# A change to a kernel

A Trainium2 kernel in raw Bass. Each change is traced through the code before it is run; then its result is given, and at the end why.

## The inputs

From the reference program:

~~~python
kernel_name = 'mk_xattn_ffn_d1_seqx_r4_3c2c3c'
~~~

The reference program's inputs, by name, type and shape:

~~~text
x: float32 [16, 256, 256]
ctx_1024: float32 [16, 256, 256]
L0_xattn_ifgate_w: float32 [16, 768]
L0_xattn_ifgate_b: float32 [16]
L0_xattn_outnorm_w: float32 [256]
L0_ffn_w1_w: float32 [1024, 256]
L0_ffn_w1_s: float32 [1024]
L0_ffn_w2_w: float32 [1024, 256]
L0_ffn_w2_s: float32 [1024]
L0_ffn_h1_w: float32 [1024, 1024]
L0_ffn_h1_s: float32 [1024]
L0_ffn_h2_w: float32 [1024, 1024]
L0_ffn_h2_s: float32 [1024]
L0_ffn_w3_w: float32 [256, 1024]
L0_ffn_w3_s: float32 [256]
~~~

## The kernel

This version passes the check below. Parts that the changes do not touch are left out, as marked.

~~~python
from contextlib import ExitStack
import numpy as np
import concourse.bass as bass
from concourse import mybir
ALU = mybir.AluOpType
ACT = mybir.ActivationFunctionType
AX = mybir.AxisListType
F32 = mybir.dt.float32
F32R = mybir.dt.float32r
BF16 = mybir.dt.bfloat16
I32 = mybir.dt.int32
P = 128
BATCH, SEQ, DIM = 16, 256, 256
HEADS, DH = 8, 32
HID = 1024
TILES = SEQ // P
CH = DIM // P
KH = HID // P
ROWGRP = P // DH
# ... lines 20 to 27 left out
W = 2
PAIRS = BATCH // W
NT = W * SEQ
Q = W * TILES
BH = W * HEADS
UNIT = 1024
# ... lines 34 to 37 left out
UNIT_W3 = UNIT_H2 + KH
UNITS = UNIT_W3 + KH * DIM // UNIT
# ... lines 40 to 47 left out
GATE_COLS = ROW_FLOOR + BH
ROW_LOW = 64
SPLIT_COLS = ROW_LOW + GATE_COLS
# ... lines 51 to 61 left out
def build(nc, x, ctx_tok, ctx_t, gate_w, gate_b, outnorm_w, w_cols, scales, w3_s, out):
    with ExitStack() as stack:
        def sb(name, shape, dt=F32):
            return stack.enter_context(nc.sbuf_tensor(name, shape, dt))
        def sem(name):
            return stack.enter_context(nc.semaphore(name))
        x1_kept = nc.dram_tensor("x1_kept", [PAIRS, P, Q, DIM], F32, kind="Internal").ap()
# ... lines 69 to 77 left out
        h_sq = decay[:, 0:Q * DIM]
        work = sb("work", [P, GELU, NT])
        xs = [sb(f"xs{n}", [P, Q, DIM]) for n in range(2)]
        z = sb("z", [P, Q, DIM])
# ... lines 82 to 94 left out
        z2 = num[:, 0:Q * DIM].rearrange("p (q d) -> p q d", q=Q)
        y_tmp = num[:, 0:Q * DIM].rearrange("p (b n) -> p b n", b=W)
        w3s_b = sb("w3s_b", [P, DIM])
        ident_half = num[:, 672:672 + P // 2].bitcast(BF16)
        future_half = num[:, 736:736 + P // 2].bitcast(BF16)
        gw_plain = w3s_b[:].rearrange("p (c g) -> p c g", g=2 * ROW_FLOOR)
        gain_b = sb("gain_b", [P, DIM])
# ... lines 102 to 118 left out
        ps_f = stack.enter_context(nc.psum_tensor("ps_f", [P, 4, NT], F32))
# ... lines 120 to 190 left out
        s_ecols = sem("s_ecols")
        s_floor = sem("s_floor")
        s_mask = sem("s_mask")
        s_exp = sem("s_exp")
        s_qk = sem("s_qk")
        s_smat = sem("s_smat")
        s_kwt = sem("s_kwt")
        s_st = sem("s_st")
        s_state = sem("s_state")
        s_pv = sem("s_pv")
        s_farmm = sem("s_farmm")
        s_far = sem("s_far")
        s_near = sem("s_near")
        s_num = sem("s_num")
        s_mix = sem("s_mix")
        s_resid = sem("s_resid")
        s_x1kept = sem("s_x1kept")
        s_norm2 = sem("s_norm2")
        s_z2 = sem("s_z2")
        s_z2T = sem("s_z2T")
        s_z2hi = sem("s_z2hi")
        s_z2lo = sem("s_z2lo")
        s_ab = sem("s_ab")
        s_silu = sem("s_silu")
        s_hf = sem("s_hf")
        s_hi1 = sem("s_hi1")
        s_lo1 = sem("s_lo1")
        s_mm = sem("s_mm")
        s_gelu = sem("s_gelu")
        s_hi = sem("s_hi")
        s_lo = sem("s_lo")
        s_ymm = sem("s_ymm")
        s_ysc = sem("s_ysc")
        s_y = sem("s_y")
# ... lines 225 to 230 stand in the diff
        def zT(j):
            return work[:, 0:CH] if first(j) else zT_buf[:]
        def ctxT(j):
            return work[:, CH:2 * CH] if first(j) else ctxT_buf[:]
        def plain(j):
            return j < W
        gate_low = decay[0:GATE_COLS, Q * DIM:Q * DIM + SEQ]
        gate_sum = decay[0:GATE_COLS, Q * DIM + SEQ:Q * DIM + 2 * SEQ]
        f_row = state[0:BH, 0:SEQ]
        m_row = state[0:BH, SEQ:2 * SEQ]
        gate_out = ps_a[:, 2, 0:SEQ]
        rows_out = ps_a[:, 2, SEQ:SEQ + TILES * ROWS]
        FIRST_WEIGHED = (2, 3, 0, 1)
        gained = work[:, CH:2 * CH].rearrange("p c n -> p (c n)")
        mixed = z[:].rearrange("p q d -> p (q d)")
        keys_part = zT_buf[0:GATE_COLS, 0, 0:SEQ]
        CENTRED = (2, 3)
        def gate_of(j):
            return ps_a[:, 3, 0:SEQ] if isinstance(j, int) and j == 1 else gate_out
        def x1_first(q):
            return ps_f[:, q, 0:DIM]
        def x_landed(j):
            return s_xin[j % 2], 16 * (j // 2 + j % 2)
        def spread_out(h):
            return ps_f[:, h // 2, h % 2 * SEQ:(h % 2 + 1) * SEQ]
        def score_out(j, b, rowgrp):
            return ps_f[:, rowgrp] if first(j) and b else ps_a[:, rowgrp]
        def value_out(j, b, t):
            if first(j):
                return (ps_f if b else ps_a)[:, 2 + t, 0:HEADS * DV]
            return ps_a[:, 2 + b, 0:HEADS * DV]
        def resident(i):
            return xs[i % 2] if isinstance(i, int) else xs[0]
        def turn_of(i):
            return 2 * i % 4 if isinstance(i, int) else 0
# ... lines 266 to 293 left out
        def _(sp):
            def load_z(j):
                sp.wait_ge(s_zT, j)
                sp.dma_start(z[:], x[j]).then_inc(s_zin, 16)
            def load_ctxT(j):
                reuse(sp, s_qk, W * j if j > 1 else 0)
                sp.dma_start(ctxT(j), ctx_t[j]).then_inc(s_ctxT[j % 2], 16)
            def load_v(j):
                reuse(sp, s_pv, Q * j)
                reuse(sp, s_kwt, j)
                sp.dma_start(v_aug[:], ctx_tok[j]).then_inc(s_v, 16)
            def load_x(j):
                reuse(sp, s_out, 16 * (j - 1))
                sp.dma_start(xs[j % 2][:], x[j]).then_inc(s_xin[j % 2], 16)
            def keep_rows(j):
                sp.wait_ge(s_scan, SCAN_STEPS * j + 3)
                for b in range(W):
                    reuse(sp, s_mall[b], 16 * (j - 1))
                sp.dma_start(m_rows, m_row).then_inc(s_mst, 16)
            def spread_max(j):
                sp.wait_ge(s_mst, 16 * j)
                sp.wait_ge(s_pv, Q * j)
                if j == 1:
                    sp.wait_ge(s_mixed, 1)
                else:
                    sp.wait_ge(s_mix, MIX_STEPS * (j - 2) + 5)
                for b in range(W):
                    part = slice(b * HEADS, (b + 1) * HEADS)
                    sp.dma_start(decay[:, b * HEADS * SEQ:(b + 1) * HEADS * SEQ].rearrange("p (h t) -> p h t", h=HEADS),
                                 m_rows[part].rearrange("(o h) t -> o h t", o=1).to_broadcast([P, HEADS, SEQ]))\
                      .then_inc(s_mall[b], 16)
            def keep_x1(j):
                sp.wait_ge(s_resid, RESIDUAL_STEPS * (j + 1))
                sp.dma_start(x1_kept[j], xs[j % 2][:]).then_inc(s_x1kept, 16)
            def store(i):
                sp.wait_ge(s_y, W * (i + 1))
                sp.dma_start(out[i], xs[i % 2][:]).then_inc(s_out, 16)
# ... lines 331 to 341 stand in the diff
                else:
                    sp.wait_ge(s_inexact, n - RAW + 1)
                sp.dma_start(raw(n), w_cols[:, n * UNIT:(n + 1) * UNIT]).then_inc(s_raw[n % RAW], 16)
            sp.dma_start(xs[0][:, 0:TILES], x[0][:, 0:TILES]).then_inc(s_x_first[0], 16)
            sp.dma_start(gw_in, gate_w).then_inc(s_gw, 16)
            sp.wait_ge(s_gb0, 1)
            sp.dma_start(gb_in[:], gate_b).then_inc(s_const, 16)
            load_x(1)
            load_ctxT(1)
            load_v(0)
            sp.dma_start(gain_b[:], outnorm_w.to_broadcast([P, DIM])).then_inc(s_gain, 16)
            sp.dma_start(scl[:], scales).then_inc(s_scl, 16)
            keep_rows(1)
            spread_max(1)
            sp.wait_ge(s_gate, 2)
            sp.dma_start(w3s_b[:], w3_s.to_broadcast([P, DIM])).then_inc(s_w3s, 16)
            load_v(1)
            keep_x1(0)
            for i in range(PAIRS):
                j, g = i + 1, i + 2
                if j < PAIRS and j > 1:
                    load_x(j)
                if g < PAIRS:
                    load_z(g)
                    load_ctxT(g)
                    load_v(g)
                if j < PAIRS:
                    keep_x1(j)
                if g < PAIRS:
                    keep_rows(g)
                    spread_max(g)
                if i == PAIRS - 2:
                    for n in range(COMPARED_BEFORE_LAST + RAW):
                        load_raw(n)
                if i == PAIRS - 1:
                    for n in range(COMPARED_BEFORE_LAST + RAW, UNITS):
                        load_raw(n)
                    store_last(i)
                else:
                    store(i)
# ... lines 382 to 387 stand in the diff
                g = PAIRS + i
                sp.wait_ge(s_out, 16 * g)
                sp.sem_inc(s_alone, 1)
                sp.dma_start(xs[0][:], x1_kept[bass.ds(i, 1)].rearrange("b p q d -> (b p) q d")).then_inc(s_x1in, 16)
                for q, u in enumerate(ORDER):
                    if q < STAGE:
                        sp.wait_ge(s_ymm, Q * g)
                    elif q < 2 * STAGE:
                        sp.wait_ge(s_ab, KH * g + (KH // 2 if q < STAGE + 2 else KH))
                    else:
                        sp.wait_ge(s_mm, 2 * KH * g + q - 2 * STAGE + 1)
                    sp.sem_inc(s_alone, 1)
                    sp.dma_start(stage[:, q % STAGE * UNIT:(q % STAGE + 1) * UNIT], w_cols[:, u * UNIT:(u + 1) * UNIT])\
                      .then_inc(s_unit[q % STAGE], 16)
                sp.wait_ge(s_y, W * g + W)
                sp.sem_inc(s_alone, 1)
                sp.dma_start(out[bass.ds(i, 1)].rearrange("b p q d -> (b p) q d"), xs[0][:]).then_inc(s_out, 16)
                sp.wait_ge(s_out, 16 * g + 16)
                sp.sem_inc(s_alone, 1)
            if_general(sp, general_path, flag)
        @block.gpsimd
        def _(pool):
            pool.memset(gb_in[:], 0.0).then_inc(s_gb0, 1)
            def load_weights(loads):
                for n in loads:
                    layer, units = LOADS[n]
                    start = sum(u for _, u in LOADS[:n]) * UNIT
                    part = slice(start, start + units * UNIT)
                    pool.dma_start(wgt[:, part], w_cols[:, part]).then_inc(s_wgt[layer], 16)
            def place_gate_weights():
                pool.wait_ge(s_gw, 16)
                pool.wait_ge(s_gw_plain, 1)
                dst = gw_plain.rearrange("p c (k e) -> p c k e", k=2)[:, :, :, HEADS:2 * HEADS]
                src = gw_in.rearrange("p c (k g) -> p c k g", k=2)
                pool.tensor_copy(dst[:, 0:CH], src[:, 0:CH]).then_inc(s_gw_plain, 1)
                pool.tensor_tensor(dst[:, CH:2 * CH], src[:, CH:2 * CH], src[:, 2 * CH:3 * CH], ALU.add).then_inc(s_gw_plain, 1)
            def split_gate_weights():
                pool.memset(gw_split[:].bitcast(F32), 0.0).then_inc(s_gw_clear, 1)
                pool.tensor_copy(gw[:, 0:CH], gw_in[:, 0:CH]).then_inc(s_gw_whole, 1)
                pool.tensor_tensor(gw[:, CH:2 * CH], gw_in[:, CH:2 * CH], gw_in[:, 2 * CH:3 * CH], ALU.add).then_inc(s_gw_whole, 1)
                pool.wait_ge(s_gw_whole, 2)
                pool.wait_ge(s_gw_clear, 1)
                for k, r0 in enumerate((ROW_G, ROW_FLOOR)):
                    at = slice(HEADS + r0, 2 * HEADS + r0)
                    pool.tensor_copy(gw_split[:, :, at], gw[:, :, k * HEADS:(k + 1) * HEADS]).then_inc(s_gw_split, 1)
                pool.wait_ge(s_gw_split, 2)
                for k, r0 in enumerate((ROW_G, ROW_FLOOR)):
                    at = slice(HEADS + r0, 2 * HEADS + r0)
                    low = slice(ROW_LOW + HEADS + r0, ROW_LOW + 2 * HEADS + r0)
                    pool.tensor_tensor(gw_split[:, :, low], gw[:, :, k * HEADS:(k + 1) * HEADS], gw_split[:, :, at].bitcast(F32),
                                       ALU.subtract).then_inc(s_gw_split, 1)
            def weigh_keys(j):
# ... lines 440 to 442 left out
                for b in range(W):
                    w = e_cols[:, 0, 1, b * HEADS:(b + 1) * HEADS].rearrange("p (h o) -> p h o", o=1).to_broadcast([P, HEADS, DH])
                    last = pool.tensor_tensor(k_wt[:, b], v_aug[:, b * TILES, :, 0:DH], w, ALU.mult)
                last.then_inc(s_kwt, 1)
            def first_gain():
# ... lines 448 to 450 left out
                for q, ready in enumerate((s_near_first, s_num_first, s_near, s_num)):
# ... lines 452 to 456 left out
                    pool.tensor_tensor(dst, src, gain, ALU.mult).then_inc(s_gained, 1)
# ... lines 458 to 487 left out
            pool.tensor_scalar(gain_b[:], gain_b[:], 1.0, None, ALU.add).then_inc(s_gain, 1)
# ... lines 489 to 501 left out
        def _(act):
# ... lines 503 to 548 left out
            def decay_cols(j):
                act.wait_ge(s_cols, j + 1)
                reuse(act, s_num, j)
                for k, r0 in enumerate((ROW_FLOOR, ROW_CHUNK)):
                    last = act.activation(e_cols[:, :, k, :], cols[:, :, r0:r0 + BH], ACT.Exp)
                last.then_inc(s_ecols, 1)
            def decays(j, b):
                for n in range(CH * b, CH * (b + 1)):
                    act.wait_ge(s_mask, MASK_STEPS * j + n + 1)
                    part = decay[:, n * ROWGRP * SEQ:(n + 1) * ROWGRP * SEQ]
                    act.activation(part, part, ACT.Exp, scale=-1.0).then_inc(s_exp, 1)
            def first_decays(c):
                act.wait_ge(s_mask, 2 * c + 2)
                part = decay[:, c * ROWGRP * SEQ:(c + 1) * ROWGRP * SEQ]
                act.activation(part, part, ACT.Exp, scale=-1.0).then_inc(s_exp, 1)
            def masked_decays(bank):
                act.wait_ge(s_spread, HEADS // 2 + bank + 1)
                for h in (2 * bank, 2 * bank + 1):
# ... lines 567 to 570 left out
                if bank % 2:
                    last.then_inc(s_exp, 1)
            def first_near(b, done):
                act.wait_ge(s_pv, TILES * (b + 1))
                near = value_out(0, b, 0)
                act.activation(num[:].rearrange("p (b t e) -> p b t e", b=W, t=TILES)[:, b, 0], near, ACT.Copy).then_inc(done, 1)
# ... lines 577 to 599 left out
            def scale_first():
                act.wait_ge(s_norm_root, 1)
                for n, q in enumerate(CENTRED):
# ... lines 603 to 613 left out
            def silu(i, m):
                bank = (turn_of(i) + 2 * m) % 4
                act.wait_ge(s_ab, KH * i + m + 1)
                act.activation(work[:, m % 2], ps_f[:, bank], ACT.Silu, scale=scl[:, 0, m:m + 1]).then_inc(s_silu, 1)
# ... lines 618 to 620 left out
            def gelu(i, layer, m):
# ... lines 622 to 627 left out
                act.activation(work[:, m % GELU], ps_f[:, (turn_of(i) + m) % 4], ACT.Gelu,
# ... lines 629 to 664 left out
            act.dma_start(xs[0][:, TILES:Q], x[0][:, TILES:Q]).then_inc(s_x_first[1], 16)
# ... lines 666 to 680 left out
            for bank in range(1, HEADS // 2):
                masked_decays(bank)
# ... lines 683 to 704 left out
        def _(dve):
# ... lines 706 to 710 left out
            def rsqrt(chain, base, tile, n):
                v, half, prod, y = (tile[:, k, 0:n] for k in range(4))
                link(chain, base, dve.tensor_scalar(half.bitcast(I32), v.bitcast(I32), 1, None, ALU.logical_shift_right))
                link(chain, base, dve.tensor_scalar(y.bitcast(I32), half.bitcast(I32), -1.0, float(RSQRT_SEED), ALU.mult, ALU.add))
                for _ in range(3):
                    link(chain, base, dve.tensor_tensor(prod, y, y, ALU.mult))
                    link(chain, base, dve.scalar_tensor_tensor(prod, prod, -0.5, v, ALU.mult, ALU.mult))
                    link(chain, base, dve.scalar_tensor_tensor(y, prod, 1.5, y, ALU.add, ALU.mult))
            def newton(tile, n, done=None):
                v, half, prod, y = (tile[:, k, 0:n] for k in range(4))
                link(s_lead, 0, dve.tensor_tensor(prod, y, y, ALU.mult))
                link(s_lead, 0, dve.scalar_tensor_tensor(prod, prod, -0.5, v, ALU.mult, ALU.mult))
                refined = dve.scalar_tensor_tensor(y, prod, 1.5, y, ALU.add, ALU.mult)
                if done is None:
                    link(s_lead, 0, refined)
                else:
                    refined.then_inc(done, 1)
                    dve.wait_ge(done, 1)
            def first_norm_stats(src):
# ... lines 730 to 736 left out
                dve.tensor_scalar(nw[:, 0, 0:Q], mv[:, :, 1], LN_EPS, None, ALU.add).then_inc(s_var, 1)
            def first_norm_apply(root, src, dst, done):
                dve.wait_ge(s_root, root + 1)
                newton(nw, Q)
                for q in range(Q):
                    dve.tensor_scalar(dst[:, q], src[:, q], mv[:, q, 0:1], nw[:, 3, q:q + 1], ALU.subtract, ALU.mult).then_inc(done, 1)
                dve.wait_ge(done, Q)
            def norm_stats(chain, j, src):
# ... lines 745 to 754 left out
                link(chain, base, dve.tensor_scalar(nw[:, 0, 0:Q], mv[:, :, 1], LN_EPS, None, ALU.add))
# ... lines 756 to 758 left out
            def norm_apply(j, src, dst, done):
                for q in range(Q):
                    last = dve.tensor_scalar(dst[:, q], src[:, q], mv[:, q, 0:1], nw[:, 3, q:q + 1], ALU.subtract, ALU.mult)
                last.then_inc(done, 1)
                dve.wait_ge(done, j)
            def norm_1_stats(j):
# ... lines 765 to 768 left out
                norm_stats(s_norm1, j, xs[j] if plain(j) else z)
            def norm_1_apply(j):
                if plain(j):
                    dve.wait_ge(s_zT, j)
                norm_apply(j, xs[j] if plain(j) else z, z, s_z)
# ... lines 774 to 777 left out
            def add_gate_low(j):
                dve.wait_ge(s_gate_low, j - W + 1)
                dve.tensor_tensor(gate_sum, gate_out[0:GATE_COLS], gate_low, ALU.add).then_inc(s_gate_sum, 1)
            def scan_f(j):
# ... lines 782 to 784 left out
                dve.tensor_tensor_scan(f, f, f, 0.0, ALU.add, ALU.max).then_inc(s_scan, 1)
            def shift_g(j):
# ... lines 787 to 790 left out
                dve.scalar_tensor_tensor(g, g, CAP, f, ALU.mult, ALU.add).then_inc(s_scan, 1)
# ... lines 792 to 802 left out
            def offsets(j):
# ... lines 804 to 808 left out
                dve.tensor_scalar(rows[ROW_CHUNK:ROWS, P:SEQ], m[:, P:SEQ], -1.0, c, ALU.mult, ALU.add).then_inc(s_scan, 1)
            def first_masks():
                dve.wait_ge(s_cols, 1)
                for h in range(HEADS):
                    dve.wait_ge(s_spread, h // 2 + 1)
                    for t in range(TILES):
                        row = ROW_G + h
                        last = dve.scalar_tensor_tensor(decay_of(0, h, t), spread_out(h)[:, t * P:(t + 1) * P],
                                                        cols[:, t, row:row + 1], future[:], ALU.subtract, ALU.add)
                    if h % 2:
                        last.then_inc(s_mask, 1)
            def masks(j):
                dve.wait_ge(s_cols, j + 1)
                for b in range(W):
                    dve.wait_ge(s_mall[b], 16 * j)
                    for c in range(CH):
                        for h in range(c * ROWGRP, (c + 1) * ROWGRP):
                            for t in range(TILES):
                                part = decay_of(b, h, t)
                                row = ROW_G + b * HEADS + h
                                last = dve.scalar_tensor_tensor(part, part, cols[:, t, row:row + 1], future[:],
                                                                ALU.subtract, ALU.add)
                        last.then_inc(s_mask, 1)
            def floors(j):
                dve.wait_ge(s_ecols, j + 1)
                e = e_cols[:, :, 0, :].rearrange("p t (b h) -> p b t h", b=W)
                for b in range(W):
                    last = dve.tensor_scalar(floor[:, b], e[:, b], BACKEND_EPS, None, ALU.add)
                last.then_inc(s_floor, 1)
            def weigh_scores(j, b):
                for r in FIRST_WEIGHED if first(j) else range(ROWGRP):
# ... lines 840 to 842 left out
                    dve.scalar_tensor_tensor(s, score_out(j, b, r).rearrange("p (c n) -> p c n", c=CH), SCORE_SCALE, s, ALU.mult, ALU.mult)\
                       .then_inc(s_smat, 1)
            def take_state(j):
# ... lines 846 to 848 left out
                dve.tensor_tensor(state[:].rearrange("p (b n) -> p b n", b=W), ps_a[:, 0:W, 0:HEADS * DV], mask, ALU.mult)\
                   .then_inc(s_state, 1)
            def take_far(j):
# ... lines 852 to 854 left out
                dve.tensor_tensor(far, ps_a[:, 0:W, 0:HEADS * DV].rearrange("p b (h d) -> p b h d", d=DV), u, ALU.mult)\
                   .then_inc(s_far, 1)
            def take_num(j):
# ... lines 858 to 860 left out
                dve.tensor_tensor(dst, ps_a[:, 2:4, 0:HEADS * DV], state[:].rearrange("p (b n) -> p b n", b=W), ALU.add)\
                   .then_inc(s_num, 1)
            def first_num(b):
# ... lines 864 to 869 left out
                dve.tensor_tensor(dst, value_out(0, b, 1), far, ALU.add).then_inc(s_num if b else s_num_first, 1)
                dve.wait_ge(s_num if b else s_num_first, 1)
            def first_reduce(t):
# ... lines 873 to 875 left out
                link(s_lead, 0, dve.tensor_reduce(sums, squares, AX.X, ALU.add))
            def first_residual():
                dve.wait_ge(s_zT, 2)
                for q in range(Q):
                    at = slice(q * HEADS, (q + 1) * HEADS)
                    per_head = den[:, 0, at].rearrange("p (h o) -> p h o", o=1).to_broadcast([P, HEADS, DH])
                    dve.wait_ge(s_gained, q + 1)
                    dve.tensor_tensor(mixed.rearrange("p (n d) -> p n d", d=DH)[:, at], gained.rearrange("p (n d) -> p n d", d=DH)[:, at],
                                      per_head, ALU.mult).then_inc(s_mixed, 1)
            def keep_first_x1(half):
                dve.wait_ge(s_mixed, Q)
                dve.wait_ge(s_x1, Q)
                at = slice(half * TILES, (half + 1) * TILES)
                dve.tensor_tensor(xs[0][:, at], z[:, at], xs[0][:, at], ALU.add).then_inc(s_resid, 1 + half)
            def first_norm_2_stats():
# ... lines 891 to 897 left out
                dve.tensor_scalar(nw[:, 0, 0:Q], mv[:, :, 1], LN_EPS, None, ALU.add).then_inc(s_var, 1)
                dve.tensor_scalar(minus_mean[:], mv[:, :, 0], -1.0, None, ALU.mult).then_inc(s_mean, 1)
            def first_norm_2_apply():
                dve.wait_ge(s_root, 3)
                newton(nw, Q, s_norm_root)
                for q in range(Q):
                    if q not in CENTRED:
                        dve.tensor_scalar(z2[:, q], x1_first(q), mv[:, q, 0:1], nw[:, 3, q:q + 1], ALU.subtract, ALU.mult).then_inc(s_z2_first, 1)
            def first_divide():
# ... lines 907 to 909 left out
                link(s_lead, 0, dve.scalar_tensor_tensor(den[:, 0], total, -1.0, total, ALU.mult, ALU.max))
                dve.scalar_tensor_tensor(den[:, 0], den[:, 0], BACKEND_EPS,
                                         floor[:].rearrange("p b t h -> p (b t h)"), ALU.add, ALU.max).then_inc(s_floored, 1)
                dve.wait_ge(s_floored, 1)
                link(s_lead, 0, dve.reciprocal(den[:, 1], den[:, 0]))
            def first_mix():
                link(s_lead, 0, dve.tensor_tensor(rms[:, 2], rms[:, 2], den[:, 1], ALU.mult))
                link(s_lead, 0, dve.scalar_tensor_tensor(rms[:, 2], rms[:, 2], 1.0 / DH, den[:, 1], ALU.mult, ALU.mult))
                dve.tensor_scalar(rms[:, 0], rms[:, 2], RMS_EPS, None, ALU.add).then_inc(s_var, 1)
                dve.wait_ge(s_root, 2)
                newton(rms, Q * HEADS)
                link(s_lead, 0, dve.tensor_tensor(den[:, 0], rms[:, 3], den[:, 1], ALU.mult))
            def mix_divide(j):
# ... lines 923 to 928 left out
                link(s_mix, base, dve.scalar_tensor_tensor(den[:, 0], total, -1.0, total, ALU.mult, ALU.max))
                link(s_mix, base, dve.scalar_tensor_tensor(den[:, 0], den[:, 0], BACKEND_EPS,
                                                           floor[:].rearrange("p b t h -> p (b t h)"), ALU.add, ALU.max))
                link(s_mix, base, dve.reciprocal(den[:, 1], den[:, 0]))
            def mix_square(j):
                base = MIX_STEPS * (j - 1)
                sq = h_sq.rearrange("p (n d) -> p n d", d=DH)
                link(s_mix, base, dve.tensor_tensor(sq, heads[:, :, 0:DH], heads[:, :, 0:DH], ALU.mult))
                link(s_mix, base, dve.tensor_reduce(rms[:, 2], sq, AX.X, ALU.add))
                link(s_mix, base, dve.tensor_tensor(rms[:, 2], rms[:, 2], den[:, 1], ALU.mult))
                link(s_mix, base, dve.scalar_tensor_tensor(rms[:, 2], rms[:, 2], 1.0 / DH, den[:, 1], ALU.mult, ALU.mult))
                link(s_mix, base, dve.tensor_scalar(rms[:, 0], rms[:, 2], RMS_EPS, None, ALU.add))
            def mix_rsqrt(j):
                base = MIX_STEPS * (j - 1)
                rsqrt(s_mix, base, rms, Q * HEADS)
                link(s_mix, base, dve.tensor_tensor(den[:, 0], rms[:, 3], den[:, 1], ALU.mult))
                assert count[s_mix] == MIX_STEPS
            def residual(j):
# ... lines 947 to 949 left out
                dve.tensor_tensor(h, h, per_head, ALU.mult).then_inc(s_resid, 1)
# ... lines 951 to 953 left out
                dve.tensor_tensor(split, split, gain, ALU.mult).then_inc(s_resid, 1)
                dve.wait_ge(s_resid, n + 2)
                dve.wait_ge(*x_landed(j))
                kept = xs[j % 2][:].rearrange("p q (h d) -> p (q h) d", d=DH)
                dve.tensor_tensor(kept, h, kept, ALU.add).then_inc(s_resid, 1)
# ... lines 959 to 964 left out
                    dve.tensor_tensor(z2_lo[:, 1], ps_a[:, 1], z2_hi[:, 1].bitcast(F32), ALU.subtract).then_inc(s_z2lo, 1)
                    return
                dve.wait_ge(s_z2hi, j + 1)
                dve.tensor_tensor(z2_lo, ps_a[:, 0:CH], z2_hi.bitcast(F32), ALU.subtract).then_inc(s_z2lo, 1)
            def swiglu(i, m):
                n = KH * i + m
                bank = (turn_of(i) + 2 * m + 1) % 4
                dve.wait_ge(s_silu, n + 1)
                if m >= 2:
                    dve.wait_ge(s_lo1, n - 1)
                dve.scalar_tensor_tensor(work[:, 2 + m % 2], ps_f[:, bank], scl[:, 1, m:m + 1], work[:, m % 2],
                                         ALU.mult, ALU.mult).then_inc(s_hf, 1)
            def lo_1(i, m):
                dve.wait_ge(s_hi1, KH * i + m + 1)
                dve.tensor_tensor(h_lo[0][:, m], work[:, 2 + m % 2], h_hi[0][:, m].bitcast(F32), ALU.subtract).then_inc(s_lo1, 1)
            def lo(i, layer, m):
                dve.wait_ge(s_hi, 2 * KH * i + KH * layer + m + 1)
                dve.tensor_tensor(h_lo[1 - layer][:, m], work[:, m % GELU], h_hi[1 - layer][:, m].bitcast(F32),
                                  ALU.subtract).then_inc(s_lo, 1)
            def finish(i):
                kept = resident(i)[:].rearrange("p (b t) d -> p b (t d)", b=W)
                scale = w3s_b[:].rearrange("p (o d) -> p o d", o=1).to_broadcast([P, TILES, DIM])
                if first(i):
                    dve.wait_ge(s_w3s, 16)
                for b in range(W):
                    dve.wait_ge(s_ymm, Q * i + W * TILES - W + b + 1)
                    bank = (turn_of(i) + b) % 4
                    dve.tensor_tensor(y_tmp[:, b].rearrange("p (t d) -> p t d", t=TILES),
                                      ps_f[:, bank].rearrange("p (t d) -> p t d", t=TILES), scale, ALU.mult).then_inc(s_ysc, 1)
                if isinstance(i, int):
                    dve.wait_ge(s_x1kept, 16 * i + 16)
                for b in range(W):
                    dve.wait_ge(s_ysc, W * i + b + 1)
                    dve.tensor_tensor(kept[:, b], y_tmp[:, b], kept[:, b], ALU.add).then_inc(s_y, 1)
# ... lines 999 to 1008 stand in the diff
                    scaled = dve.tensor_tensor(y_tmp[:, b, at], ps_f[:, bank, 0:DIM], w3s_b[:], ALU.mult)
                    if t:
                        scaled.then_inc(s_ysc, 1)
                        dve.wait_ge(s_ysc, W * i + b + 1)
                    else:
                        scaled.then_inc(s_tail_scaled, 1)
                        dve.wait_ge(s_tail_scaled, b + 1)
                        dve.wait_ge(s_x1kept, 16 * i + 16)
                    kept = resident(i)[:, q]
                    dve.tensor_tensor(kept, y_tmp[:, b, at], kept, ALU.add).then_inc(s_y if t else s_tail_y, 1)
            def compare(n):
                if n == 0:
                    for layer in range(LAYERS):
                        weights_in(dve, layer)
                dve.wait_ge(s_raw[n % RAW], 16 * (n // RAW) + 16)
                if n >= 2:
                    dve.wait_ge(s_inexact, n - 1)
                dve.scalar_tensor_tensor(marks(n), raw(n), 1.0, wgt[:, n * UNIT:(n + 1) * UNIT].bitcast(F32),
                                         ALU.mult, ALU.not_equal, accum_out=inexact[:, n:n + 1]).then_inc(s_inexact, 1)
            def sum_inexact():
                dve.wait_ge(s_inexact, UNITS)
                dve.tensor_reduce(inexact_sum[:], inexact[:], AX.X, ALU.add).then_inc(s_inexact_sum, 1)
            def batch(i, a_stage, g_stage, last=False):
                j, g = i + 1, i + 2
                for m in range(KH):
                    swiglu(i, m)
                    if first(i) and m < W:
                        keep_first_x1(m)
                    if m >= 1:
                        lo_1(i, m - 1)
                lo_1(i, KH - 1)
                if a_stage:
                    masks(j)
                    floors(j)
# ... lines 1043 to 1061 left out
                if a_stage:
# ... lines 1063 to 1065 left out
                    norm_2_stats(j, xs[j % 2])
                for m in range(KH):
                    lo(i, 1, m)
                    if a_stage and m == 1:
                        norm_rsqrt(s_norm2, j)
                        norm_2_apply(j, xs[j % 2])
# ... lines 1072 to 1092 left out
            first_norm_stats(xs[0])
            first_norm_apply(0, xs[0], z, s_z_first)
            dve.wait_ge(s_const, 16)
            dve.tensor_scalar(gb[:], gb_in[:], 1.0 / CAP, None, ALU.mult).then_inc(s_gb, 1)
# ... lines 1097 to 1126 left out
            def general_path(i):
                g = PAIRS + i
                dve.wait_ge(s_x1in, 16 * i + 16)
                norm_2_stats(g, xs[0])
                norm_rsqrt(s_norm2, g)
                norm_2_apply(g, xs[0])
# ... lines 1133 to 1136 left out
        def _(pe):
            def turn(src, to, done):
                for c in range(CH):
                    for q in range(Q):
                        last = pe.transpose(to[:, c, q * P:(q + 1) * P], src[:, q, c * P:(c + 1) * P], ident[:])
                last.then_inc(done, 1)
# ... lines 1143 to 1149 left out
            def turn_first(src, ready, half_done, done):
                for q in range(Q):
                    pe.wait_ge(ready, q + 1)
                    for c in range(CH):
                        last = pe.transpose(ps_a[:, c, q * P:(q + 1) * P], src[:, q, c * P:(c + 1) * P], ident[:])
                        if q == Q - 1:
                            last.then_inc(done if c else half_done, 1)
# ... lines 1157 to 1161 left out
            def plain_gates(j, source, base):
                to = gate_of(j)[0:GATE_COLS]
                for c in range(CH):
                    if first(j) and base == 0:
                        pe.wait_ge(s_zTe if c else s_zTe_first, 1)
                    for b in range(W):
                        at = slice(HEADS * (1 - b), HEADS * (1 - b) + GATE_COLS)
                        last = pe.matmul(to, gw_plain[:, base + c, at], source[:, c, b * SEQ:(b + 1) * SEQ],
                                         start=(base == CH and b == 0 and c == 0), stop=(base == 0 and b == W - 1 and c == CH - 1))
                return last
            def plain_gates_keys(j):
                pe.wait_ge(s_gw_plain, 3)
                pe.wait_ge(s_ctxT[j], 16)
                if j:
                    to = gate_of(1)[0:GATE_COLS]
                    for c in range(CH):
                        for b in range(W):
                            at = slice(HEADS * (1 - b), HEADS * (1 - b) + GATE_COLS)
                            last = pe.matmul(to, gw_plain[:, CH + c, at], ctxT(j)[:, c, b * SEQ:(b + 1) * SEQ],
# ... lines 1181 to 1192 left out
            def first_x1_kept():
                pe.wait_ge(s_square, W)
                pe.wait_ge(s_num, 1)
                for q in range(Q):
                    pe.matmul(x1_first(q), ident[:], xs[0][:, q], start=True, stop=False)
# ... lines 1198 to 1221 left out
            def gates(j):
# ... lines 1223 to 1226 left out
                to = gate_out[0:SPLIT_COLS]
                for b in range(W):
                    at = slice(HEADS * (1 - b), HEADS * (1 - b) + SPLIT_COLS)
                    for c in range(CH):
                        for part in (keys_hi, keys_lo):
                            pe.matmul(to, gw_split[:, CH + c, at], part[:, c, b * SEQ:(b + 1) * SEQ],
                                      start=(b == 0 and c == 0 and part is keys_hi), stop=False)
                pe.wait_ge(s_zlo, j - W + 1)
                for b in range(W):
                    at = slice(HEADS * (1 - b), HEADS * (1 - b) + SPLIT_COLS)
                    for c in range(CH):
                        for part in (normed_hi, normed_lo):
                            last = pe.matmul(to, gw_split[:, c, at], part[:, c, b * SEQ:(b + 1) * SEQ], start=False,
                                             stop=(b == W - 1 and c == CH - 1 and part is normed_lo))
# ... lines 1241 to 1246 left out
            def scores(j, b):
# ... lines 1248 to 1256 left out
                for t in range(TILES):
                    for c in range(CH):
                        for r in range(ROWGRP):
                            d = slice(r * DH, (r + 1) * DH)
                            col = (c * TILES + t) * P
                            at = slice((b * TILES + t) * P, (b * TILES + t + 1) * P)
                            last = pe.matmul(score_out(j, b, r)[:, col:col + P], ctxT(j)[d, c, at], zT(j)[d, c, at], start=True, stop=True)
                last.then_inc(s_qk, 1)
            def make_state(j):
                pe.wait_ge(s_kwt, j + 1)
                pe.wait_ge(s_smat, SMAT_STEPS * j + (ROWGRP if first(j) else SMAT_STEPS))
                for b in range(W):
                    for h in range(HEADS):
                        strip = slice(h % ROWGRP * DH, (h % ROWGRP + 1) * DH)
# ... lines 1271 to 1273 left out
            def values_of_head(j, b, h, t):
                for n in range(STRIPS):
                    strip = slice(n * STRIP, (n + 1) * STRIP)
# ... lines 1277 to 1279 left out
            def first_values(b, part):
                pe.wait_ge(s_smat, ROWGRP * b + 2 * part + 2)
                for r in FIRST_WEIGHED[2 * part:2 * part + 2]:
                    for h in (r, r + ROWGRP):
                        for t in range(TILES):
                            if (b, part) == (0, 1):
                                for n in range(W):
                                    strip = slice(n * P // W, (n + 1) * P // W)
# ... lines 1288 to 1298 left out
            def read_state(j):
                pe.wait_ge(s_state, j + 1)
                for b in range(W):
                    at = slice((b * TILES + 1) * P, (b * TILES + 2) * P)
# ... lines 1303 to 1307 left out
            def columns(u, col, width, as_is):
                if as_is:
                    slot = ORDER.index(u) % STAGE
                    return stage[:, slot * UNIT + col:slot * UNIT + col + width]
                return wgt[:, u * UNIT + col:u * UNIT + col + width]
            def moving(a, as_is):
                return a.bitcast(F32) if as_is else a
            def swiglu(i, m, as_is):
                bank = (turn_of(i) + 2 * m) % 4
                if m == 1:
                    reuse(pe, s_ysc, W * i)
                if m >= 2:
                    pe.wait_ge(s_hf, KH * i + m - 1)
                per = KH // N_W1
                for half, base in enumerate((UNIT_W1, UNIT_W2)):
                    if as_is and m % per == 0:
                        pe.wait_ge(*unit_landed(i - PAIRS, base + m // per))
                    for c in range(CH):
                        w = columns(base + m // per, (m % per * CH + c) * P, P, as_is)
                        pe.matmul(ps_f[:, bank + half], w, moving(z2_hi[:, c], as_is), start=(c == 0), stop=False)
                        last = pe.matmul(ps_f[:, bank + half], w, moving(z2_lo[:, c], as_is), start=False, stop=(c == CH - 1))
                last.then_inc(s_ab, 1)
            def first_swiglu():
                for part, landed in ((z2_hi, (s_z2hi_first, s_z2hi)), (z2_lo, (s_z2lo_first, s_z2lo))):
                    for c in range(CH):
                        pe.wait_ge(landed[c], 1)
                        for half, base in enumerate((UNIT_W1, UNIT_W2)):
                            last = pe.matmul(ps_f[:, half], columns(base, c * P, P, False), part[:, c],
                                             start=(part is z2_hi and c == 0), stop=(part is z2_lo and c == CH - 1))
                last.then_inc(s_ab, 1)
            def hidden(i, layer, m, ks, as_is):
                group = KH * layer + m
                unit = UNIT_H1 + group
                bank = (turn_of(i) + m) % 4
                if ks[0] == 0:
                    if as_is:
                        pe.wait_ge(*unit_landed(i - PAIRS, unit))
                    if group < 4:
                        pe.wait_ge(s_hf, KH * i + 7 + group // 2)
                    else:
                        pe.wait_ge(s_gelu, 2 * KH * i + group - 3)
                for k in ks:
                    if m < 2:
                        if layer == 0:
                            pe.wait_ge(s_lo1, KH * i + k + 1)
                        else:
                            pe.wait_ge(s_lo, 2 * KH * i + k + 1)
                    w = columns(unit, k * P, P, as_is)
                    pe.matmul(ps_f[:, bank], w, moving(h_hi[layer][:, k], as_is), start=(k == 0), stop=False)
                    last = pe.matmul(ps_f[:, bank], w, moving(h_lo[layer][:, k], as_is), start=False, stop=(k == KH - 1))
                if ks[-1] == KH - 1:
                    last.then_inc(s_mm, 1)
            def hidden_layer(i, layer, as_is, between, within, after):
                for k in range(KH - 1):
                    for m in range(2):
                        hidden(i, layer, m, (k,), as_is)
                    between(k)
                for m in range(2):
                    hidden(i, layer, m, range(KH - 1, KH), as_is)
                    after(m)
                for m in range(2, KH):
                    hidden(i, layer, m, range(KH // 2), as_is)
                    within(m)
                    hidden(i, layer, m, range(KH // 2, KH), as_is)
                    after(m)
            def count_inexact():
                pe.wait_ge(s_inexact_sum, 1)
# ... lines 1375 to 1390 stand in the diff
                if final:
                    for t in range(TILES):
                        part(0, t, range(KH - 1))
# ... lines 1394 to 1401 stand in the diff
                for b in range(W):
                    part(b, 0, range(KH - 1, KH)).then_inc(s_ymm, 1)
                for b in range(W):
                    part(b, 1, range(KH)).then_inc(s_ymm, 1)
            def batch(i, a_stage, g_stage, as_is=False, last=False):
                j, g = i + 1, i + 2
                if as_is:
                    pe.wait_ge(s_y, W * i)
                weights_in(pe, 0)
                if not first(i):
                    pe.wait_ge(s_z2lo, i + 1)
                if first(i):
                    first_swiglu()
                for m in range(1 if first(i) else 0, KH):
                    swiglu(i, m, as_is)
                    if first(i) and m == 2:
                        turn_rows(1)
                    if a_stage and m == 4:
                        scores(j, 0)
                def after_2(m):
                    if a_stage and m == 3:
                        scores(j, 1)
                    if a_stage and m == 5:
                        make_state(j)
                        values(j, 0, 0)
                        values(j, 0, 1)
                def after_3(m):
                    if g_stage and m == 2:
                        gates(g)
                    if a_stage and m == 7:
                        turn_z2(j)
                    if g_stage and m == 7:
                        turn_rows(g)
                def within_2(m):
                    if a_stage and m == 7:
# ... lines 1437 to 1447 left out
                hidden_layer(i, 0, as_is, between_2, within_2, after_2)
                weights_in(pe, 2)
                hidden_layer(i, 1, as_is, between_3, within_3, after_3)
                weights_in(pe, 3)
                project(i, as_is, last)
            def keep_clock(products, bank):
                for _ in range(products):
                    pe.matmul(bank[:, 0:P], ident[:], ident[:], start=True, stop=True)
            def keep_clock_wide(products, bank):
                moving_in = ident[:].rearrange("p (o n) -> p o n", o=1).to_broadcast([P, NT // P, P])
                for _ in range(products):
                    pe.matmul(bank.rearrange("p (o n) -> p o n", o=NT // P), ident[:], moving_in, start=True, stop=True)
            pe.wait_ge(s_ident, 5)
            keep_clock_wide(2, ps_f[:, 3])
            keep_clock(2, ps_f[:, 3])
            plain_gates_keys(0)
            turn_first(z, s_z_first, s_zT_first, s_zT)
            keep_clock(2, ps_f[:, 3])
            plain_gates_normed(0)
            plain_gates_keys(1)
            keep_clock_wide(2, ps_f[:, 3])
            keep_clock(2, ps_f[:, 3])
# ... lines 1470 to 1476 left out
            for bank in range(HEADS // 2):
                pe.wait_ge(s_mask, bank + 1)
                spread_maxima(1, 2 * bank)
                if bank == 1:
# ... lines 1481 to 1500 left out
            def general_path(i):
                turn_z2(PAIRS + i)
                batch(PAIRS + i, False, False, as_is=True)
            if_general(pe, general_path)
def kernel(x, ctx_1024, L0_xattn_ifgate_w, L0_xattn_ifgate_b, L0_xattn_outnorm_w, L0_ffn_w1_w, L0_ffn_w1_s, L0_ffn_w2_w,
# ... lines 1506 to 1508 left out
    def tok(a):
        return np.ascontiguousarray(np.asarray(a).reshape(PAIRS, Q, P, DIM).transpose(0, 2, 1, 3))
# ... lines 1511 to 1518 left out
    def down(w):
        n = KH * DIM // UNIT
        return np.asarray(w).reshape(DIM, n, KH // n, P).transpose(1, 3, 2, 0).reshape(n, P, UNIT)
# ... lines 1522 to 1528 left out
    for k, r0 in enumerate((ROW_G, ROW_FLOOR)):
        for b in range(W):
            gate_b[r0 + b * HEADS:r0 + (b + 1) * HEADS, 0] = np.asarray(L0_xattn_ifgate_b)[k * HEADS:(k + 1) * HEADS]
    arrays = {
        "x": tok(x), "ctx_tok": v_aug, "ctx_t": ctx_t, "gate_w": gate_w, "gate_b": gate_b,
        "outnorm_w": np.ascontiguousarray(np.asarray(L0_xattn_outnorm_w).reshape(1, DIM)),
        "w_cols": w_cols, "scales": scales, "w3_s": np.ascontiguousarray(np.asarray(L0_ffn_w3_s).reshape(1, DIM)),
# ... lines 1536 to 1538 left out
    out = nc.dram_tensor("out", (PAIRS, P, Q, DIM), F32, kind="ExternalOutput").ap()
    build(nc, out=out, **args)
    got = run_bass_kernel_spmd(nc, [arrays], core_ids=[0]).results[0]["out"]
    return np.ascontiguousarray(np.asarray(got).transpose(0, 2, 1, 3).reshape(BATCH, SEQ, DIM))
~~~

## The check

Each version is built for the chip and then run in the instruction-level simulator with its race detector on. The run must end, and the outputs must be finite and agree with the reference within bounds. A version can fail by a data race, a semaphore race, a deadlock, NaN or inf, wrong values, a read of memory that it has not written, or a refusal by the build. The simulator fills memory that was never written with NaN and refuses most reads of bytes that still belong to an earlier tile. The race detector takes semaphore waits and drains, with what follows from them, as order. Queue order serves between TensorE's matmuls and transposes, except in the row-tile case below; on another engine it does not order a compute instruction's write after an earlier compute instruction's read, whatever the distance. It also counts as data races, when nothing orders them, two engines on one PSUM bank and 32-partition quadrant, reads included; two matmuls from different row tiles of one tiling mode into one bank and quadrant; and two Pool instructions in which different Q7 cores both read or both write the same 16 partitions, the cores being counted from each operand's start partition. A wait on an engine's compute instruction covers its earlier compute instructions. Most reads of SBUF or PSUM bytes last written under another tensor's name are refused, padding included.

## Change 1, to the kernel above

~~~diff
--- before.py
+++ after.py
@@ -225,6 +225,10 @@
         s_out = sem("s_out")
         s_tail_scaled = sem("s_tail_scaled")
         s_tail_y = sem("s_tail_y")
+        s_half_mm = sem("s_half_mm")
+        s_half_scaled = sem("s_half_scaled")
+        s_half_y = sem("s_half_y")
+        s_half_out = sem("s_half_out")
         s_tail_out = [sem(f"s_tail_out{n}") for n in range(Q - 1)]
         def first(j):
             return isinstance(j, int) and j == 0
@@ -331,11 +335,17 @@
             def store_last(i):
                 for q in range(Q):
                     b, t = q // TILES, q % TILES
+                    if q == Q - 1:
+                        sp.wait_ge(s_half_y, 1)
+                        sp.dma_start(out[i][:, q, 0:P], xs[i % 2][:, q, 0:P]).then_inc(s_half_out, 16)
+                        sp.wait_ge(s_y, W * (i + 1))
+                        sp.dma_start(out[i][:, q, P:DIM], xs[i % 2][:, q, P:DIM]).then_inc(s_out, 16)
+                        return
                     if t:
                         sp.wait_ge(s_y, W * i + b + 1)
                     else:
                         sp.wait_ge(s_tail_y, b + 1)
-                    sp.dma_start(out[i][:, q], xs[i % 2][:, q]).then_inc(s_out if q == Q - 1 else s_tail_out[q], 16)
+                    sp.dma_start(out[i][:, q], xs[i % 2][:, q]).then_inc(s_tail_out[q], 16)
             def load_raw(n):
                 if n < RAW:
                     sp.wait_ge(s_mix, MIX_STEPS * (PAIRS - 1))
@@ -382,6 +392,7 @@
             flag = load_general(sp)
             for n in range(Q - 1):
                 sp.wait_ge(s_tail_out[n], 16)
+            sp.wait_ge(s_half_out, 16)
             sp.wait_ge(s_x1kept, 16 * PAIRS)
             sp.wait_ge(s_out, 16 * PAIRS)
             def general_path(i):
@@ -999,10 +1010,22 @@
             def decide():
                 dve.wait_ge(s_inexact_all, 1)
                 dve.tensor_scalar(general[:], ps_a[0:1, 0, 0:1], 0.0, None, ALU.is_gt).then_inc(s_general, 1)
+            def finish_halves(i):
+                for half, done in enumerate((s_half_mm, s_ymm)):
+                    cut = slice(half * P, (half + 1) * P)
+                    dve.wait_ge(done, Q * (i + 1) if half else 1)
+                    scaled = y_tmp[:, W - 1, (TILES - 1) * DIM:][:, cut]
+                    kept = resident(i)[:, Q - 1, cut]
+                    dve.tensor_tensor(scaled, ps_f[:, (turn_of(i) + (0 if half else Q - 1)) % 4, cut], w3s_b[:, cut], ALU.mult).then_inc(s_ysc if half else s_half_scaled, 1)
+                    dve.wait_ge(s_ysc if half else s_half_scaled, W * (i + 1) if half else 1)
+                    dve.tensor_tensor(kept, scaled, kept, ALU.add).then_inc(s_y if half else s_half_y, 1)
             def finish_last(i):
                 for q in range(Q):
                     b, t = q // TILES, q % TILES
                     at, bank = slice(t * DIM, (t + 1) * DIM), (turn_of(i) + q) % 4
+                    if q == Q - 1:
+                        finish_halves(i)
+                        return
                     dve.wait_ge(s_ymm, Q * i + q + 1)
                     if q == TILES:
                         decide()
@@ -1375,16 +1398,18 @@
                 pe.matmul(ps_a[0:1, 0, 0:1], inexact_sum[:], ones[:], start=True, stop=True).then_inc(s_inexact_all, 1)
             def project(i, as_is, final):
                 per = UNIT // DIM
-                def part(b, t, ks):
+                def part(b, t, ks, cut=slice(0, DIM), late=False):
                     q = b * TILES + t
                     n = q if final else b
-                    bank, col = (turn_of(i) + n) % 4, 0 if final else t * DIM
+                    bank, col = (turn_of(i) + (0 if late else n)) % 4, 0 if final else t * DIM
+                    if late:
+                        pe.wait_ge(s_tail_scaled, 1)
                     for k in ks:
                         if as_is and k % per == 0:
                             pe.wait_ge(*unit_landed(i - PAIRS, UNIT_W3 + k // per))
                         pe.wait_ge(s_lo, 2 * KH * i + KH + max(k + 1, 5 + n))
-                        w = columns(UNIT_W3 + k // per, k % per * DIM, DIM, as_is)
-                        to = ps_f[:, bank, col:col + DIM]
+                        w = columns(UNIT_W3 + k // per, k % per * DIM, DIM, as_is)[:, cut]
+                        to = ps_f[:, bank, col:col + DIM][:, cut]
                         pe.matmul(to, moving(h_hi[0][:, k, q * P:(q + 1) * P], as_is), w, start=(k == 0), stop=False)
                         last = pe.matmul(to, moving(h_lo[0][:, k, q * P:(q + 1) * P], as_is), w, start=False, stop=(k == KH - 1))
                     return last
@@ -1394,8 +1419,9 @@
                     for t in range(TILES):
                         part(0, t, range(KH - 1, KH)).then_inc(s_ymm, 1)
                     count_inexact()
-                    for t in range(TILES):
-                        part(1, t, range(KH)).then_inc(s_ymm, 1)
+                    part(1, 0, range(KH)).then_inc(s_ymm, 1)
+                    part(1, 1, range(KH), slice(0, P)).then_inc(s_half_mm, 1)
+                    part(1, 1, range(KH), slice(P, DIM), True).then_inc(s_ymm, 1)
                     return
                 for b in range(W):
                     part(b, 0, range(KH - 1))
~~~

### Trace

**1. The diff, hunk by hunk.**
- Semaphores: adds `s_half_mm`, `s_half_scaled`, `s_half_y`, `s_half_out`.
- `store_last`: the q=3 store becomes two DMAs, columns 0:128 (`s_half_out`) and 128:256 (`s_out`).
- SP tail: adds `sp.wait_ge(s_half_out, 16)`.
- `finish_halves`: new on DVE. It touches `ps_f`, `w3s_b`, `y_tmp`, `xs[1]`, `s_ymm`, `s_ysc`, `s_y` and the new names `s_half_mm`, `s_half_scaled`, `s_half_y`. `finish_last` returns through it at q=3.
- `part`: gains `cut` and `late`; `late` selects another bank and waits on `s_tail_scaled`.
- Final branch of `project`: (1,1) becomes two calls, one incrementing `s_half_mm` and one `s_ymm`.

**2. Constants.** P=128, DIM=256, Q=4, W=2, TILES=2, KH=8, PAIRS=8. The final path has i=7, so `turn_of(7)` = 14 % 4 = 2 and `resident(7)` is `xs[1]`. `ps_f` is [128, 4, 512] fp32, so each second index is one 2 KiB bank.

**3. Banks on both sides.** PE uses `(turn_of(i) + (0 if late else n)) % 4`. q0 gives bank 2, q1 bank 3, q2 bank 0, and the first half of q3 bank 1. The late half gives bank 2, with `to = ps_f[:, 2, 0:256][:, 128:256]`. DVE reads `(turn_of(i) + (0 if half else Q-1)) % 4`: bank 1 columns 0:128 for half 0, bank 2 columns 128:256 for half 1. The sides agree.

**4. Does the late half overwrite or collide with q0 in bank 2?** Its first matmul has `start=True`, which by the Trainium skill's PSUM page clears the bits of the whole bank in the quadrants written. The q0 group ended with k=7 earlier on PE, so no partial sum is open there. DVE's only read of q0 is `scaled = dve.tensor_tensor(y_tmp[:, b, at], ps_f[:, bank, 0:DIM], ...)`, and that instruction carries `scaled.then_inc(s_tail_scaled, 1)`. The late call begins with `pe.wait_ge(s_tail_scaled, 1)`. The increment sits on the reading instruction itself, so the read has completed before the first late matmul.

**5. Can another increment meet that wait?** `s_tail_scaled` is incremented by DVE at q0 (1) and q2 (2). DVE waits for value 1 before going further, so value 1 can only mean q0. No printed line of the general path touches it, since there `late` is False.

**6. Is DVE reading bank 1 while PE writes it?** Half 0 waits for `s_half_mm` at 1, which is on the sixteenth and last matmul into bank 1. PE then moves to bank 2. DVE's other reads nearby are bank 3 (q1), bank 0 (q2) and `ps_a` bank 0 (`decide`). None of these is bank 2. Half 1 reads bank 2 only after `s_ymm` reaches Q·8 = 32, which the late call's last matmul supplies. Had both halves shared bank 1, the read of half 0 would have met PE's writes; the separate bank avoids this.

**7. Earlier users of banks 1 and 2.** The hidden layer's m=7 used bank (2+7) % 4 = 1. Both halves of q3 have n=3, so every k waits for `s_lo` at 2·8·7 + 8 + 8. The eighth `lo` of that layer waits on its `s_hi`, and works from `work` which the GELU filled out of PSUM; the same threshold guarded the old q3. Bank 2 has since passed through q0, closed in step 4.

**8. Semaphore sums for i=7.**
- `s_ymm`: q0, q1, q2 and late half give 29, 30, 31, 32, still four. `finish_last` waits 29, 30, 31, then 32.
- `s_ysc`: q1 gives 15, half 1 gives 16. Half 1 waits W·8 = 16.
- `s_y`: q1 gives 15, half 1 gives 16. SP waits 15 for q1 and 16 for the last DMA.
- `s_half_mm`, `s_half_scaled`, `s_half_y`: one increment, wait 1.
- `s_out`: seven stores plus one give 128 = 16·PAIRS. `s_half_out`: 16.
The general path's bases (`Q * g`, `W * i`) therefore stay right.

**9. Deadlock?** PE's new wait needs DVE's q0 multiply, which needs `s_ymm` 29, issued before `count_inexact()`. DVE then needs `s_x1kept` 128, from `keep_x1(7)` issued on SP long before `store_last`. `decide` needs `s_inexact_all`, which PE issues before the (1,0) part and hence before the late wait. PE's wait depends on none of its later work. SP waits `s_tail_y` 1, `s_y` 15, `s_tail_y` 2, `s_half_y` 1, `s_y` 16, in the order DVE produces them. There is no cycle.

**10. DVE halves and memory.** `y_tmp[:, 1, 256:][:, cut]` is [128, 128], the bytes q3 used before. The multiply writes it, then DVE waits on that very increment before the add reads it, so the same-engine read-after-write is fenced. The halves occupy disjoint columns of `y_tmp` and of `xs[1][:, 3]`. Are the in-place writes after the `x1_kept` DMA's read? DVE waited for `s_x1kept` at 128 during q0 and q2, which covers the halves.

**11. DMA of half 0 against the DVE write of half 1.** SP reads columns 0:128 after `s_half_y`, while DVE writes 128:256. These are disjoint bytes in SBUF, and in `out` too. Half 1's DMA follows `s_y` 16. Both DMAs are joined at the tail by `s_half_out` 16 and `s_out` 128, before `general_path` could rewrite `out`.

**12. General path reuse.** PE waits `s_y` 16 at i=8 before its projections and products; that increment is DVE's last add, so the reads of banks 1 and 2 are behind it. `h_hi[0]` is still read by the late matmuls, and `s_y` 16 follows `s_ymm` 32, so these are over too.

**13. Operands and build.** The weight slice is `columns(...)[:, cut]`, 128 columns in the same dtype as before, with stationary 128×128. The output is 128 fp32 in one bank. Each DVE multiply has one PSUM input and one SBUF input. All slices have equal shapes. Non-final calls take the default `slice(0, DIM)`, a no-op. Four more semaphores come under the limit only if the unseen count allows; the printed names give no sign of nearness.

**14. Values.** Each output column still sums the same sixteen products in the same k order, times the same `w3s_b` columns, plus the same residual.

**15. Weighing.** No fault was found. The riskiest access is the late half's write into bank 2, closed by `pe.wait_ge(s_tail_scaled, 1)` against the increment on q0's reading multiply. The remaining doubt lies in omitted lines. The forecast is that the version will pass.

Verdict before the run: it passes the check (chance of passing: 92 in 100).

### Result

The version passed the check.

## Why change 1 passed

A near version failed with a data race:

~~~text
PsumBankConflict: PSUM bank conflict (core 0): DVE READ(ps_f) and the earlier PE WRITE(ps_f) both use PSUM bank 1, partitions 0-31, and nothing orders them: the earlier instruction is PE instruction #4824 and engine DVE is only synchronized with PE instructions through #4808.
Prior Instruction I-10343 :  PE Matmult out=[dt.float32@ps_f_set+640:[[2048, 128], [1, 128]]] in=[dt.float32r@wgt_set+22400:[[22528, 128], [1, 128]], dt.float32r@h_lo0_set+3968:[[4096, 128], [1, 128]]] start_tensor_calc=False stop_tensor_calc=True tile_size=(128, 128) tile_position=(0, 0)  update:S[s_ymm]++1
[cut]
~~~

From that version to this one:

~~~diff
--- before.py
+++ after.py
@@ -1017,5 +1017,5 @@
                     scaled = y_tmp[:, W - 1, (TILES - 1) * DIM:][:, cut]
                     kept = resident(i)[:, Q - 1, cut]
-                    dve.tensor_tensor(scaled, ps_f[:, (turn_of(i) + Q - 1) % 4, cut], w3s_b[:, cut], ALU.mult).then_inc(s_ysc if half else s_half_scaled, 1)
+                    dve.tensor_tensor(scaled, ps_f[:, (turn_of(i) + (0 if half else Q - 1)) % 4, cut], w3s_b[:, cut], ALU.mult).then_inc(s_ysc if half else s_half_scaled, 1)
                     dve.wait_ge(s_ysc if half else s_half_scaled, W * (i + 1) if half else 1)
                     dve.tensor_tensor(kept, scaled, kept, ALU.add).then_inc(s_y if half else s_half_y, 1)
@@ -1399,8 +1399,10 @@
             def project(i, as_is, final):
                 per = UNIT // DIM
-                def part(b, t, ks, cut=slice(0, DIM)):
+                def part(b, t, ks, cut=slice(0, DIM), late=False):
                     q = b * TILES + t
                     n = q if final else b
-                    bank, col = (turn_of(i) + n) % 4, 0 if final else t * DIM
+                    bank, col = (turn_of(i) + (0 if late else n)) % 4, 0 if final else t * DIM
+                    if late:
+                        pe.wait_ge(s_tail_scaled, 1)
                     for k in ks:
                         if as_is and k % per == 0:
@@ -1420,5 +1422,5 @@
                     part(1, 0, range(KH)).then_inc(s_ymm, 1)
                     part(1, 1, range(KH), slice(0, P)).then_inc(s_half_mm, 1)
-                    part(1, 1, range(KH), slice(P, DIM)).then_inc(s_ymm, 1)
+                    part(1, 1, range(KH), slice(P, DIM), True).then_inc(s_ymm, 1)
                     return
                 for b in range(W):
~~~

The easiest place to break is the overlap this change wants: DVE scales the first half of q=3 while PE computes the second. For i=7, `turn_of` gives 2, so the first half is in bank (2+3) % 4 = 1.

In the near version the second half also went to bank 1. The message shows it: the PE output at `ps_f_set+640` is 512+128, which is bank 1, column 128. DVE was synchronized with PE only through #4808, and the write was #4824. The gap of 16 is the late half's eight k steps times two matmuls. `s_half_mm` covers the first half only. The columns are disjoint, but by the message and the Trainium skill's PSUM page a conflict goes by bank and quadrant, not by column.

Here `(0 if late else n)` and `(0 if half else Q - 1)` send the second half to bank 2 on both engines. Bank 2 held q=0, whose DVE read carries `scaled.then_inc(s_tail_scaled, 1)`; `pe.wait_ge(s_tail_scaled, 1)` holds the late matmuls until that read is complete. DVE reads bank 2 again only after `s_ymm` reaches 32, given by the last late matmul. The wait cannot hang: q=0's multiply needs only `s_ymm` at 29, issued earlier on PE. Dropping that wait was not run.

The trace in hindsight. The forecast was right. Steps 4 and 6 decided it: the wait that frees bank 2, and the separate bank that keeps DVE's read of bank 1 away from PE's writes. Step 6 named in advance the conflict that the near version's message reports.



Step 7 leans on partly omitted `gelu` lines for earlier readers of bank 1, and step 13 on an unseen semaphore count. The pass settles that the build accepts the four added semaphores and that the detector finds no conflict there in the run made. It settles nothing about the chip.

To carry over. When a PSUM result is split so that one engine reads the first part while TensorE writes the second, check that the parts lie in different banks (or quadrants), and that the bank taken over is freed by a wait on its previous reader.
